# Two cross-attention layers, each followed by a routed mixture-of-experts layer

A Trainium2 kernel in raw Bass, and a series of changes to it. Each change is traced through the code, then its result is given.

The kernel runs 4096 tokens of width 256 through two cross-attention layers over 64 context keys; layer 0 feeds experts with a fixed capacity, and layer 1 feeds top-2 experts. For each layer `attention_setup` folds the query and key weights into M and the value and output weights into N, and each product is evacuated from PSUM as a high part on Scalar and a low part on Vector. `attention` then runs a software pipeline over 32 token tiles, with `t` from -8 to `NT + 4`, in which M is built at `t` -8 to -5 and N at `t` -4 to -1. SBUF buffers sit at fixed KiB offsets of one arena, and stages reuse each other's bytes. Every order between engines is an explicit semaphore count, and semaphores shared by both layers are waited on above the base that layer 0 left.

## The inputs

The reference program's inputs, by name, type and shape:

~~~text
x: float32 [4, 1024, 256]
ctx_768: float32 [4, 64, 192]
mask_BxS2_bk0: bool [4, 64]
L0_xattn_W_q: float32 [256, 512]
L0_xattn_W_k: float32 [192, 512]
L0_xattn_W_v: float32 [192, 512]
L0_xattn_W_o: float32 [512, 256]
L0_xattn_b_o: float32 [256]
L0_ffn_Wr: float32 [256, 8]
L0_ffn_W1: float32 [8, 256, 1024]
L0_ffn_W2: float32 [8, 1024, 256]
L1_xattn_w_q: float32 [256, 1024]
L1_xattn_w_k: float32 [192, 1024]
L1_xattn_w_v: float32 [192, 1024]
L1_xattn_w_o: float32 [1024, 256]
L1_xattn_b_o: float32 [256]
L1_ffn_Wg: float32 [256, 8]
L1_ffn_W11: float32 [8, 256, 512]
L1_ffn_W12: float32 [8, 256, 512]
L1_ffn_W2: float32 [8, 512, 256]
~~~

## The kernel

This version passes the check below. Parts that the changes do not touch are left out, as marked.

~~~python
from contextlib import ExitStack
import numpy as np
import concourse.bass as bass
import concourse.mybir as mybir
from concourse.alu_op_type import AluOpType as ALU
F32 = mybir.dt.float32
F32R = mybir.dt.float32r
BF16 = mybir.dt.bfloat16
I32 = mybir.dt.int32
U8 = mybir.dt.uint8
ACT = mybir.ActivationFunctionType
AX = mybir.AxisListType
P = 128
B, SEQ, D = 4, 1024, 256
TOK = B * SEQ
NT = TOK // P
KC = D // P
KEYS, CTX, DH = 64, 192, 64
CP = CTX // 2
E = 8
EPS = 1e-5
BIG = -3.3895313892515355e38
G = 4
CAP = int(1.25 * TOK / E)
# ... lines 25 to 28 left out
ROOM = TOK + T1
IDLE_ROW = E * ROOM
D1_ROWS = IDLE_ROW + T1
NT1 = (2 * TOK + E * (T1 - 1)) // T1
META = 4
DW = D + META
def is_int(v):
    return isinstance(v, (int, np.integer))
def wait(eng, sem, value):
    if not is_int(value) or value > 0:
        eng.wait_ge(sem, value)
class Chain:
    def __init__(self, eng, sem, round_, n):
        self.eng, self.sem, self.base, self.n, self.j = eng, sem, round_ * n, n, 0
    def __call__(self, ins):
        self.j += 1
        ins.then_inc(self.sem, 1)
        self.eng.wait_ge(self.sem, self.base + self.j)
    def end(self):
        assert self.j == self.n, (self.j, self.n)
class Steps:
    def __init__(self, eng, sem, start, steps, need=wait):
        self.eng, self.sem, self.start, self.steps, self.need, self.j = eng, sem, start, list(steps), need, 0
    def add_wait(self, sem, value):
        self.steps.insert(0, (sem, value))
    def more(self, n, hold=()):
        while n > 0 and self.steps:
            if isinstance(self.steps[0], tuple) and any(self.steps[0][0] is s for s in hold):
                return
            s = self.steps.pop(0)
            if isinstance(s, tuple):
                self.need(self.eng, *s)
                continue
            if self.j:
                self.need(self.eng, self.sem, self.start + self.j)
            s().then_inc(self.sem, 1)
            self.j += 1
            n -= 1
class Stage:
    pass
def counted(base):
    def need(eng, sem, value):
        if not is_int(value) or value > 0:
            eng.wait_ge(sem, base.get(sem, 0) + value)
    return need
class Program:
    def __init__(self, nc):
        self.nc = nc
        self.keep = ExitStack()
        self.shared = {}
    def sb(self, name, shape, dt=F32):
        return self.keep.enter_context(self.nc.sbuf_tensor(name, shape, dt))
    def at(self, kib, name, shape, dt=F32):
        size = int(np.prod(shape[1:])) * mybir.dt.size(dt)
        assert int(kib * 1024) % 32 == 0 and kib * 1024 + size <= ARENA * 1024, (name, kib, size)
        return self.nc.alloc_sbuf_tensor_at(name, shape, dt, offset=self.arena + int(kib * 1024))
    def sem(self, name):
        return self.nc.alloc_semaphore(name=name)
    def both(self, name):
        if name not in self.shared:
            self.shared[name] = self.sem(name)
        return self.shared[name]
ARENA = 172
HALF = 1 / 16
def constants(p, ins):
    p.arena = p.nc.sbuf_base + -p.nc.sbuf_base % 512
    pad = p.arena - (p.nc.sbuf_base + -p.nc.sbuf_base % 32)
    p.keep.enter_context(p.nc.sbuf_tensor("arena", [P, ARENA * 256 + pad // 4], F32))
# ... lines 97 to 114 left out
    p.psum = p.keep.enter_context(p.nc.psum_tensor("psum", [P, 8, 512], F32))
# ... lines 116 to 119 left out
    st = Stage()
    def loads(e):
        for q in range(4):
            t = slice(q * NT // 4, (q + 1) * NT // 4)
            e.dma_start(p.x[:, t, 0:D], ins["x"].rearrange("(t p) d -> p t d", p=P)[:, t, :]).then_inc(p.s_x[q], 16)
        e.wait_ge(p.s_zero, 1)
        for q in range(E):
            e.dma_start(p.d0[q * CAP:(q + 1) * CAP, :].rearrange("(p r) d -> p (r d)", p=P),
                        p.zero[:, :]).then_inc(p.s_zeroed, 16)
            r0, n = E * CAP + q * SEQ // 2, SEQ // 2
            e.dma_start(p.d0[r0:r0 + n, :].rearrange("(p r) d -> p (r d)", p=P),
                        p.zero[:, 0:n // P * D]).then_inc(p.s_zeroed, 16)
        e.dma_start(p.d1[IDLE_ROW:IDLE_ROW + T1, :].rearrange("(p r) d -> p (r d)", p=P),
                    p.zero[:, 0:T1 // P * DW]).then_inc(p.s_zeroed, 16)
        e.dma_start(p.out[TOK:TOK + T1, :].rearrange("(p r) d -> p (r d)", p=P),
                    p.zero[:, 0:T1 // P * D]).then_inc(p.s_zeroed, 16)
    def gpsimd(e):
        e.memset(p.ident[:, :], 0.0).then_inc(p.s_const, 1)
        e.memset(p.ones_b[:, :], 1.0).then_inc(p.s_const, 1)
        e.memset(p.half[:, :], -0.5).then_inc(p.s_const, 1)
        e.wait_ge(p.s_const, 3)
        e.affine_select(out=p.ident[:, :], in_=p.ident[:, :], compare_op=ALU.not_equal, fill=1.0,
                        base=0, pattern=[[-1, P]], channel_multiplier=1).then_inc(p.s_sel, 1)
        e.affine_select(out=p.below[:, :], in_=p.ones_b[:, :], compare_op=ALU.is_gt, fill=0.0,
                        base=0, pattern=[[1, P]], channel_multiplier=-1).then_inc(p.s_sel, 1)
        e.iota(p.iota_i[:, :], pattern=[[P, NT]], base=0, channel_multiplier=1).then_inc(p.s_sel, 1)
    def vector(e):
        e.memset(p.zero[:, :], 0.0).then_inc(p.s_zero, 1)
        for j in range(E):
            e.memset(p.expert8[:, :, j:j + 1], float(j)).then_inc(p.s_vec, 1)
            e.memset(p.first8[:, :, j:j + 1], float(E - j)).then_inc(p.s_vec, 1)
        e.wait_ge(p.s_sel, 3)
        e.tensor_copy(p.token[:, :], p.iota_i[:, :]).then_inc(p.s_vec, 1)
        e.tensor_copy(p.first_head[:, 0:KEYS], p.ones_b[0:1, 0:KEYS]).then_inc(p.s_head, 1)
        e.tensor_scalar(p.first_head[:, KEYS:P], p.ones_b[0:1, KEYS:P], 0.0, None, ALU.mult).then_inc(p.s_head, 1)
    st.loads, st.gpsimd, st.vector = loads, gpsimd, vector
    return st
ZEROED = 16 * (2 * E + 2)
VECTOR = 2 * E + 1
def attention_setup(p, layer, ins, base, before):
    H = 8 if layer == 0 else 16
    PR, W, INNER = H // 2, H * KEYS, H * DH
    NB = W // 512
    n = f"L{layer}_"
    at = lambda kib, name, *shape: p.at(kib, n + name, *shape)
    if layer == 0:
        m_hi, m_lo = (at(k, x, [P, B, KC, W], F32R) for k, x in ((0, "m_hi"), (16, "m_lo")))
        n_hi, n_lo = (at(k, x, [P, B, PR, D], F32R) for k, x in ((32, "n_hi"), (48, "n_lo")))
        masked = at(64, "masked", [1, B, W], BF16)
        ctxT = at(98, "ctxT", [CP, 2, B * KEYS])
        wk, wv = (at(k, x, [CP, 2, INNER]) for k, x in ((100, "wk"), (104, "wv")))
        wqT = at(108, "wqT", [P, PR, D])
        kT, vd = at(112, "kT", [P, PR, B * KEYS]), at(120, "vd", [P, PR, B, P])
        wo = at(128, "wo", [P, PR, D])
        bo = at(132, "bo", [1, D])
        bo_hi, bo_lo = (at(k, x, [1, D], F32R) for k, x in ((133, "bo_hi"), (134, "bo_lo")))
        keep_u = at(135, "keep_u", [P, B * KEYS], U8)
        keep = at(136, "keep", [P, B, 1, KEYS])
    else:
        m_hi, m_lo = (at(k, x, [P, B, KC, W], F32R) for k, x in ((0, "m_hi"), (32, "m_lo")))
        bo = at(80, "bo", [1, D])
        bo_hi, bo_lo = (at(k, x, [1, D], F32R) for k, x in ((81, "bo_hi"), (162, "bo_lo")))
        n_hi, n_lo = (at(k, x, [P, B, PR, D], F32R) for k, x in ((82, "n_hi"), (114, "n_lo")))
        kv = at(0, "kv", [P, 2 * PR, B * KEYS])
        ctxT = at(151, "ctxT", [CP, 2, B * KEYS])
        wk, wv = (at(k, x, [CP, 2, INNER]) for k, x in ((153, "wk"), (161, "wv")))
        kT = at(98, "kT", [P, PR, B * KEYS])
        wqT = at(106, "wqT", [P, PR, D])
        vd = at(146, "vd", [P, PR, B, P])
        wo = at(164, "wo", [P, PR, D])
        masked = None
    s_w, s_wo, s_zero, s_kv, s_kvc = (p.both(x) for x in ("ctx_wk_loaded", "wo_loaded", "vd_zero", "kv", "kv_copied"))
    s_m, s_mhi, s_mlo = (p.both(x) for x in ("m", "m_hi", "m_lo"))
    s_n, s_nhi, s_nlo = (p.both(x) for x in ("n", "n_hi", "n_lo"))
    s_wv, s_wq, s_next = (p.both(x) for x in ("wv_loaded", "wq_loaded", "next_row_set"))
# ... lines 195 to 197 left out
    else:
        s_kvst, s_k, s_v = (p.sem(n + x) for x in ("kv_stored", "k_loaded", "v_loaded"))
    need = counted(base)
    ps = p.psum
    RING_M = 4
    N_BANK, RING_N = 4, 3
    UNITS = 2 * PR // 4
    KV_BANKS = (0, 1, 2, 3) if layer == 0 else (5, 7)
    def kv_ps(j):
        return ps[:, KV_BANKS[j % len(KV_BANKS)], 0:B * KEYS]
    def m_bank(j, h):
        return (j + 2) % RING_M * 2 + h
    def m_ps(j):
        return ps[:, m_bank(j, 0):m_bank(j, 0) + 2, 0:B * KEYS].rearrange("p h (b k) -> p h b k", b=B)
    def m_to(t, j):
        r, c = j // KC, j % KC
        return t[:, :, c, r * P:(r + 1) * P].rearrange("p b (h k) -> p h b k", h=2)
    def n_ps(j):
        return ps[:, N_BANK + j % RING_N, 0:D]
    def context_loads(e):
        if layer == 0:
            e.dma_start(keep_u[:, :], ins["mask"].to_broadcast([P, B * KEYS])).then_inc(s_keep_u, 16)
        else:
            e.wait_ge(p.s_zeroed, ZEROED)
        e.dma_start(ctxT[:, :, :], ins["ctxT"].rearrange("(c p) k -> p c k", p=CP)).then_inc(s_w, 16)
        e.dma_start(wk[:, :, :], ins[f"wk{layer}"].rearrange("(c p) n -> p c n", p=CP)).then_inc(s_w, 16)
        e.dma_start(wv[:, :, :], ins[f"wv{layer}"].rearrange("(c p) n -> p c n", p=CP)).then_inc(s_wv, 16)
    def kv_store(e):
        for j in range(2):
            need(e, s_kvc, (j + 1) * PR)
            e.dma_start(p.kv1[j, :, :], kv[:, j * PR:(j + 1) * PR, :].rearrange("p r k -> p (r k)")).then_inc(s_kvst, 16)
    def loads(e):
        if layer == 1:
            e.wait_ge(before.s_w1lo, E)
            e.wait_ge(before.s_w2lo, E)
            e.wait_ge(before.s_up, before.UPS * (E - 1))
            e.wait_ge(s_kvst, 32)
            e.dma_start(kT[:, :, :].rearrange("p r k -> p (r k)"), p.kv1[0, :, :]).then_inc(s_k, 16)
        e.dma_start(wqT[:, :, :], ins[f"wqT{layer}"].rearrange("(r p) d -> p r d", p=P)).then_inc(s_wq, 16)
    def v_loads(e):
        need(e, s_zero, 1)
        for h in range(2):
            q = slice(h * DH, (h + 1) * DH)
            e.dma_start(vd[q, :, :, h * KEYS:(h + 1) * KEYS].rearrange("p r b k -> p (r b) k"),
                        p.kv1[1, q, :].rearrange("p (n k) -> p n k", k=KEYS)).then_inc(s_v, 16)
    def late_loads(e):
        if layer == 1:
            for h in range(2):
                e.wait_ge(before.s_st[h], 16 * E)
            e.wait_ge(before.s_rlo, 2 * E)
            e.wait_ge(before.s_sthi, 16 * 2 * E)
            e.wait_ge(before.s_stlo, 16 * 2 * E)
        e.dma_start(wo[:, :, :], ins[f"wo{layer}"].rearrange("(r p) d -> p r d", p=P)).then_inc(s_wo, 16)
        e.dma_start(bo[:, :], ins[f"bo{layer}"]).then_inc(s_bo, 16)
        e.dma_start(p.wr[layer][:, :, :], ins[f"wr{layer}"].rearrange("(c p) e -> p c e", p=P)).then_inc(s_wr, 16)
    def gpsimd(e):
        if layer == 1:
            e.wait_ge(before.s_up, before.UPS * E)
        e.memset(vd[:, :, :, :], 0.0).then_inc(s_zero, 1)
        if layer == 1:
            e.wait_ge(before.s_rlo, 2 * E)
            e.wait_ge(before.s_sthi, 16 * 2 * E)
            e.wait_ge(before.s_stlo, 16 * 2 * E)
    def tensor_kv(e, before_rows=None):
        need(e, s_w, 32)
        if layer == 1:
            before_rows.need(e, before_rows.s_xfTc, NT)
        for j in range(2 * PR):
            if j == PR:
                need(e, s_wv, 16)
            w, r = (wk, j) if j < PR else (wv, j - PR)
            need(e, s_kvc, j - len(KV_BANKS) + 1)
            for c in range(2):
                mm = e.matmul(kv_ps(j), w[:, c, r * P:(r + 1) * P], ctxT[:, c, :], start=(c == 0), stop=(c == 1))
            mm.then_inc(s_kv, 1)
        need(e, s_kvc, 2 * PR)
    def scalar_kv(e):
        for j in range(2 * PR):
            need(e, s_kv, j + 1)
            e.activation(kv[:, j, :], kv_ps(j), ACT.Copy, scale=DH ** -0.5 if j < PR else 1.0).then_inc(s_kvc, 1)
    def tensor_m(e, i):
        if i == 0:
            need(e, s_wq, 16)
            if layer == 1:
                e.wait_ge(s_k, 16)
                e.wait_ge(before.s_y, before.YS)
        for j in range(i * UNITS, (i + 1) * UNITS):
            need(e, s_mlo, j - RING_M + 1)
            r, c = j // KC, j % KC
            for h in range(2):
                q = slice(h * DH, (h + 1) * DH)
                mm = e.matmul(ps[:, m_bank(j, h), 0:B * KEYS], wqT[q, r, c * P:(c + 1) * P], kT[q, r, :],
                              start=True, stop=True)
            mm.then_inc(s_m, 1)
    def tensor_n(e, b):
        if b == 0:
            need(e, s_wo, 16)
            need(e, s_bohi, 2)
            e.wait_ge(p.s_head, 2)
            if layer == 1:
                e.wait_ge(s_v, 16 * 2)
            need(e, s_mlo, st.MS - 2)
        for r in range(PR):
            need(e, s_nlo, b * PR + r - RING_N + 1)
            o = n_ps(b * PR + r)
            mm = e.matmul(o, vd[:, r, b, :], wo[:, r, :], start=True, stop=(r > 0))
            if r == 0:
                e.matmul(o, p.first_head[:, :], bo_hi[:, :], start=False, stop=False)
                mm = e.matmul(o, p.first_head[:, :], bo_lo[:, :], start=False, stop=True)
            mm.then_inc(s_n, 1)
    def scalar_m(e, i):
        for j in range(i * UNITS, (i + 1) * UNITS):
            need(e, s_m, j + 1)
            e.activation(m_to(m_hi, j), m_ps(j), ACT.Copy).then_inc(s_mhi, 1)
    def scalar_n(e, b):
        for r in range(PR):
            need(e, s_n, b * PR + r + 1)
            e.activation(n_hi[:, b, r, :], n_ps(b * PR + r), ACT.Copy).then_inc(s_nhi, 1)
    def vector(e):
# ... lines 317 to 320 left out
            e.tensor_copy(keep[:, :, 0, :], keep_u[:, :].rearrange("p (b k) -> p b k", b=B)).then_inc(s_keep, 1)
            e.wait_ge(s_keep, 1)
        if layer == 0:
            for j in range(2 * PR):
                need(e, s_kv, j + 1)
                if j < PR:
                    e.scalar_tensor_tensor(kT[:, j, :], kv_ps(j), DH ** -0.5, keep[:, :, 0, :].rearrange("p b k -> p (b k)"),
                                           ALU.mult, ALU.mult).then_inc(s_kvc, 1)
                else:
                    need(e, s_zero, 1)
                    for h in range(2):
                        q = slice(h * DH, (h + 1) * DH)
                        cp = e.tensor_copy(vd[q, j - PR, :, h * KEYS:(h + 1) * KEYS],
                                           kv_ps(j)[q, :].rearrange("p (b k) -> p b k", b=B))
                    cp.then_inc(s_kvc, 1)
        if layer == 0:
            for b in range(B):
                e.tensor_scalar(masked[:, b, :].rearrange("p (h k) -> p h k", h=H),
                                keep[0:1, b, :, :].to_broadcast([1, H, KEYS]),
                                -BIG, BIG, ALU.mult, ALU.add).then_inc(s_masked, 1)
    def vector_bias(e):
# ... lines 342 to 345 left out
    def vector_m(e, i):
        for j in range(i * UNITS, (i + 1) * UNITS):
            need(e, s_mhi, j + 1)
            e.tensor_tensor(m_to(m_lo, j), m_ps(j), m_to(m_hi, j).bitcast(F32), ALU.subtract).then_inc(s_mlo, 1)
        if i == 3:
            vector_bias(e)
    def vector_n(e, b):
        for r in range(PR):
            need(e, s_nhi, b * PR + r + 1)
            e.tensor_tensor(n_lo[:, b, r, :], n_ps(b * PR + r), n_hi[:, b, r, :].bitcast(F32),
                            ALU.subtract).then_inc(s_nlo, 1)
    st = Stage()
    st.v_loads = v_loads
    st.context_loads, st.loads, st.late_loads, st.gpsimd, st.vector = context_loads, loads, late_loads, gpsimd, vector
    st.tensor_kv, st.scalar_kv, st.kv_store = tensor_kv, scalar_kv, kv_store
    st.s_kvst = s_kvst if layer == 1 else None
    st.tensor_m, st.tensor_n, st.scalar_m, st.scalar_n, st.vector_m, st.vector_n = \
        tensor_m, tensor_n, scalar_m, scalar_n, vector_m, vector_n
    st.m_hi, st.m_lo, st.n_hi, st.n_lo, st.masked = m_hi, m_lo, n_hi, n_lo, masked
    st.s_m, st.s_mlo, st.s_n, st.s_nlo, st.s_wr, st.s_next = s_m, s_mlo, s_n, s_nlo, s_wr, s_next
    st.s_masked = s_masked if layer == 0 else None
    st.MS, st.NS = 2 * PR, B * PR
    st.need = need
    st.done = {s_w: 32, s_wo: 16, s_zero: 1, s_kv: 2 * PR, s_kvc: 2 * PR, s_m: st.MS, s_mhi: st.MS, s_mlo: st.MS,
               s_n: st.NS, s_nhi: st.NS, s_nlo: st.NS, s_wv: 16, s_wq: 16, s_next: E, s_bo: 16, s_wr: 16, s_bohi: 2}
    return st
def attention(p, layer, ins, setup, base, before):
    ps = p.psum
    m_hi, m_lo, n_hi, n_lo, masked, wr = setup.m_hi, setup.m_lo, setup.n_hi, setup.n_lo, setup.masked, p.wr[layer]
    H = 8 if layer == 0 else 16
    CH = 1 if layer == 0 else 2
    RA = 5 if layer == 0 else 12
    NR = 18 if layer == 0 else 24
    PR, W = H // 2, H * KEYS
    NB = W // 512
    TC = T1 // P
    n = f"L{layer}_"
    GROUPS = [(a, a + G) for a in range(0, NT - G, G)] + [(NT - 4, NT - 2), (NT - 2, NT)]
    FIRST, LAST = -8, NT + 5
    LAG = 10 if layer == 0 else 9
    RING = 12
# ... lines 387 to 418 left out
    else:
# ... lines 420 to 426 left out
        num_i = small("num_i", [P, NT1], I32)
        base_row = small("base", [P, 1, E])
        first = small("first", [P, NT1, 1])
        ra, rb = (small(x, [P, NT1, 1]) for x in ("ra", "rb"))
        tail_i = small("tail_i", [P, E], I32)
        assert place["next"] <= 160
        zero = at(160, "zero", [P, TC * DW])
        s_num, s_tb, s_tab, s_tail, s_zero = (p.sem(n + x) for x in ("number", "table_steps", "table", "tails_zeroed", "zero"))
        got = at(64, "got", [P, G, D])
    S = p.both
    need = counted(base)
    s_got, s_cmb = [S(f"gathered{j}") for j in range(G)], S("combined")
    s_bn1, s_ag1, s_bn2, s_ag2 = S("stats1"), S("mean_var1"), S("stats2"), S("mean_var2")
    s_eps, s_rs, s_nb2 = S("var_eps"), S("rstd"), S("neg_mean2")
    s_xn, s_xT, s_xThi, s_xTlo = S("xn"), S("xT"), S("xT_hi"), S("xT_lo")
    s_sim, s_mx, s_exp, s_rcp, s_p = (S(x) for x in ("scores", "max", "exp", "reciprocal", "prob"))
    s_pT, s_pThi, s_pTlo, s_out, s_res = (S(x) for x in ("pT", "pT_hi", "pT_lo", "output", "residual"))
    s_xf, s_xfT, s_xfTc, s_lgp, s_lg = (S(x) for x in ("xf", "xfT", "xfT_copied", "logits", "logits_copied"))
    s_route, s_rexp, s_pos, s_posr = (S(x) for x in ("routing", "route_exp", "ranks", "ranks_copied"))
    s_scat, s_store = [S(f"scattered{j}") for j in range(RING)], [S(f"x_stored{j}") for j in range(4)]
    s_const = S("own_rows")
    S_BANK, T_BANK, O_BANK, X_BANK = 0, 4, 6, 7
    RANK0 = 256
    LOGITS = slice(RANK0 + (G + 1) * E, RANK0 + (G + 2) * E)
# ... lines 451 to 453 left out
    def scores_ps(t):
        return flat(ps[:, S_BANK + (t % 2) * NB:S_BANK + (t % 2 + 1) * NB, :])
    def pT_ps():
        return flat(ps[:, T_BANK:T_BANK + NB, :])
    def cnt(t):
        return max(0, min(t + 1, NT))
    def rank_iter(g):
        a, b = GROUPS[g]
        return b + 3 if b - a == G else b + 2
# ... lines 463 to 467 left out
    def scattered_at(t):
        return [u for u in range(NT - 4) if t == min(u + LAG, NT + 1)] + \
            {NT + 2: [NT - 4, NT - 3], NT + 4: [NT - 2, NT - 1]}.get(t, [])
    def routed(u):
        return NR * (1 + [a <= u < b for a, b in GROUPS].index(True))
    def pair(t):
        return 0 if ok(t - 1) else 1, 2 if ok(t + 6) else 1
    def nrs(t):
        return sum(1 for v in range(FIRST, t + 1) if ok(v - 1) or ok(v + 6))
    def rows2(u):
        return stage[:, u % RING, :] if layer == 0 else p.x[:, u, 0:D]
    def sync(e):
        if layer == 1:
            out_t = p.out[0:TOK, :].rearrange("(t p) d -> p t d", p=P)
            for t in range(NT):
                need(e, s_res, t + 1)
                e.dma_start(out_t[:, t, :], p.x[:, t, 0:D]).then_inc(s_store[t % 4], 16)
    def tails(e):
        need(e, s_zero, 1)
        need(e, s_tab, 1)
        for j in range(E):
# ... lines 489 to 495 left out
    def x_stored(e):
        for j in range(4):
            need(e, s_store[j], 16 * NT // 4)
    def tensor(e):
        e.wait_ge(p.s_sel, 3)
        for t in iters:
            if ok(t + 8) and t < -4:
                setup.tensor_m(e, t + 8)
            if -4 <= t < 0:
                setup.tensor_n(e, t + 4)
            if t == -3:
                setup.need(e, setup.s_mlo, setup.MS)
                if layer == 0:
                    e.wait_ge(setup.s_masked, B)
            if t == 0:
                setup.need(e, setup.s_nlo, setup.NS)
# ... lines 512 to 567 left out
            if g is not None:
                N = GROUPS[g][1] - GROUPS[g][0]
# ... lines 570 to 578 left out
    def scalar(e):
        for t in iters:
            if ok(t + 8) and t < -4:
                setup.scalar_m(e, t + 8)
            if -4 <= t < 0:
                setup.scalar_n(e, t + 4)
            if ok(t):
                need(e, s_pT, t + 1)
# ... lines 587 to 598 left out
            if ok(t + 2):
# ... lines 600 to 602 left out
                for h in range(H):
                    last = e.activation(prob[q][:, h * KEYS:(h + 1) * KEYS], scores_ps(t)[:, h * KEYS:(h + 1) * KEYS],
                                        ACT.Exp, bias=nmx[:, q, h, :], accum_out=sm[:, q, h, :])
                last.then_inc(s_exp, 1)
# ... lines 607 to 615 left out
    def gpsimd(e):
        def scatter(u):
            need(e, s_route, routed(u))
            need(e, s_xf, u + 1)
            for c in range(CH):
                dst = p.d0 if layer == 0 else p.d1
                idx = p.row0[:, u:u + 1] if layer == 0 else row1[:, u, c:c + 1]
                src = rows2(u) if layer == 0 else p.x[:, u, :]
                e.indirect_dma_start(dst[:, :], bass.IndirectOffsetOnAxis(ap=idx, axis=0),
                                     src, None).then_inc(s_scat[u % RING], 16)
        if layer == 1:
            for h in range(2):
                e.wait_ge(before.s_st[h], 16 * E)
        for t in iters:
            if ok(t + 1):
                q = (t + 1) % 2
                need(e, s_rcp, t + 2)
                pr = prob[q][:, :].rearrange("p (h k) -> p h k", h=H)
                e.tensor_tensor(pr, pr, rc[:, q, :, :].to_broadcast([P, H, KEYS]), ALU.mult).then_inc(s_p, 1)
            if layer == 1 and t == 1:
                setup.need(e, setup.s_n, setup.NS)
                e.iota(num_i[:, :], pattern=[[1, NT1]], base=0, channel_multiplier=0).then_inc(s_num, 1)
            if layer == 1 and ok(t + 8):
                need(e, s_cmb, cnt(t + 4))
                e.indirect_dma_start(got[:, t % G, :], None, p.d0[:, :],
                                     bass.IndirectOffsetOnAxis(ap=p.row0[:, t + 8:t + 9], axis=0)).then_inc(s_got[t % G], 16)
            if layer == 0 and t == LAG:
                e.wait_ge(p.s_zeroed, ZEROED)
            if t < NT - 1:
                for u in scattered_at(t):
                    scatter(u)
            if ok(t - 1) or ok(t + 6):
                lo, hi = pair(t)
                i = t % 4
                need(e, s_ag2, cnt(t - 1))
                need(e, s_ag1, cnt(t + 6))
                e.tensor_scalar(ve[:, i, lo:hi], mv[:, i, lo:hi, 1], EPS, None, ALU.add).then_inc(s_eps, 1)
                need(e, s_eps, nrs(t))
                e.tensor_tensor(rs[:, i, lo:hi], ve[:, i, lo:hi], p.half[:, lo:hi], ALU.pow).then_inc(s_rs, 1)
                if ok(t - 1):
                    need(e, s_rs, nrs(t))
                    e.tensor_scalar(nb2[:, i:i + 1], mv[:, i, 0, 0:1], -1.0, rs[:, i, 0:1],
                                    ALU.mult, ALU.mult).then_inc(s_nb2, 1)
            if t >= NT - 1:
                for u in scattered_at(t):
                    scatter(u)
    def routing(e, g):
        a, b = GROUPS[g]
        N = b - a
        bc = [P, N, E]
        TT, TS, STT, RED = e.tensor_tensor, e.tensor_scalar, e.scalar_tensor_tensor, e.tensor_reduce
        v = lambda x: x[:, 0:N, :]
        wide = lambda x: x.to_broadcast(bc)
        l = lg[:, (g % 2) * G:(g % 2) * G + N, :]
        gs = slice(a, b)
        o1 = oh[:, 0:N, 0, :]
        top = v(f1) if layer == 0 else p.x[:, gs, D + 3:D + 4]
# ... lines 673 to 761 left out
    def vector(e):
# ... lines 763 to 767 left out
        need(e, s_const, 1)
        setup.need(e, setup.s_next, E)
        todo = []
        per = 3 if layer == 0 else 4
        for t in iters:
            if ok(t + 8) and t < -4:
                setup.vector_m(e, t + 8)
            if -4 <= t < 0:
                setup.vector_n(e, t + 4)
            if t == 1 and layer == 1:
                e.memset(zero[:, :], 0.0).then_inc(s_zero, 1)
            if ok(t + 1):
                q = (t + 1) % 2
# ... lines 781 to 790 left out
            if g is not None:
                N = GROUPS[g][1] - GROUPS[g][0]
# ... lines 793 to 800 left out
            def more(k):
                k = 2 * NR if t >= NT else k
                while todo and k > 0:
                    g, s = todo[0]
                    before = s.j
                    s.more(k, (s_rexp, s_posr) if t < rank_iter(g) else (s_posr,) if t == rank_iter(g) else ())
                    k -= s.j - before
                    if s.j < NR:
                        return
                    todo.pop(0)
# ... lines 811 to 818 left out
                need(e, s_pThi, t + 1)
                e.tensor_tensor(flat(pT_lo[:, :, :]), pT_ps(), flat(pT_hi[:, :, :]).bitcast(F32),
                                ALU.subtract).then_inc(s_pTlo, 1)
            if ok(t - 1):
                need(e, s_bn2, t)
                e.bn_aggr(mv[:, t % 4, 0, :], stats[:, t % 2, 0, :]).then_inc(s_ag2, 1)
            x6 = p.x[:, t + 6, 0:D] if ok(t + 6) else None
            if ok(t + 6) and layer == 1:
                need(e, s_got[(t + 6) % G], 16 * ((t + 6) // G + 1))
                e.scalar_tensor_tensor(x6, got[:, (t + 6) % G, :], p.factor0[:, t + 6:t + 7], x6,
                                       ALU.mult, ALU.add).then_inc(s_cmb, 1)
            more(per - 2)
            if ok(t + 6) and layer == 0 and (t + 6) % (NT // 4) == 0:
                e.wait_ge(p.s_x[(t + 6) // (NT // 4)], 16)
            if ok(t + 6):
                need(e, s_cmb, t + 7 if layer == 1 else 0)
                e.bn_stats(stats[:, t % 2, 1, :], x6).then_inc(s_bn1, 1)
            more(1)
            if ok(t + 6):
# ... lines 838 to 856 left out
    st = Stage()
    st.sync, st.tensor, st.scalar, st.gpsimd, st.vector = sync, tensor, scalar, gpsimd, vector
    st.tails, st.rows_landed, st.x_stored, st.need = tails, rows_landed, x_stored, need
    st.s_out, st.s_sim, st.s_lg, st.s_posr, st.s_xfTc = s_out, s_sim, s_lg, s_posr, s_xfTc
    st.s_tab = s_tab if layer == 1 else None
    st.GROUPS = len(GROUPS)
    st.done = {s: NT for s in (s_bn1, s_ag1, s_bn2, s_ag2, s_nb2, s_xn, s_xT, s_xThi, s_xTlo, s_sim, s_mx, s_exp, s_rcp, s_p,
                               s_pT, s_pThi, s_pTlo, s_out, s_res, s_xf, s_xfT, s_xfTc, s_lgp, s_lg)}
    st.done |= {s: nrs(LAST) for s in (s_eps, s_rs)}
    st.done |= {s: len(GROUPS) for s in (s_rexp, s_pos, s_posr)}
    st.done |= {s_scat[r]: 16 * CH * len(range(r, NT, RING)) for r in range(RING)}
    st.done |= {s_route: NR * len(GROUPS), s_const: 1}
    return st
def experts_capacity(p, ins, setup, rows_from):
    ps = p.psum
    FC, TC = F0 // P, CAP // P
    HALVES = ((0, 3), (3, 2))
# ... lines 874 to 885 left out
    S = lambda name: p.sem(n + name)
    s_w1, s_w2, s_x = S("w1_loaded"), S("w2_loaded"), S("x_loaded")
    s_w1hi, s_w1lo, s_w2hi, s_w2lo, s_used = S("w1_hi"), S("w1_lo"), S("w2_hi"), S("w2_lo"), S("weights_used")
    s_xT, s_xThi, s_xTlo, s_up = S("xT"), S("xT_hi"), S("xT_lo"), S("up")
    s_hhi, s_hlo, s_dn, s_y, s_st = S("h_hi"), S("h_lo"), S("down"), S("y_copied"), [S("y_stored0"), S("y_stored1")]
    s_raw, s_rhi, s_rlo = [S("raw_loaded0"), S("raw_loaded1")], S("raw_hi"), S("raw_lo")
    s_sthi, s_stlo = S("raw_hi_stored"), S("raw_lo_stored")
    w1_d = ins["w1"].rearrange("e (c p) f -> p e c f", p=P)
    w2_d = ins["w2"].rearrange("e (m p) d -> p e m d", p=P)
    rows = p.d0[0:E * CAP, :].rearrange("(e c p) d -> p e c d", p=P, c=TC)
    UP_BANK, Y_BANK = 0, 6
    X_BANK = 0
# ... lines 898 to 905 left out
    def load_w1(q, e):
        wait(q, s_w1lo, e)
        q.dma_start(w1[:, :, :], w1_d[:, e, :, :]).then_inc(s_w1, 16)
    def load_w2(q, e):
        wait(q, s_w2lo, e)
        q.dma_start(w2[:, :, :], w2_d[:, e, :, :]).then_inc(s_w2, 16)
    def load_x(q, e):
        wait(q, s_xT, TC * e)
        q.dma_start(xin[:, :, :], rows[:, e, :, :]).then_inc(s_x, 16)
    def load_raw(q, e, j):
        wait(q, s_rlo, 2 * e + j - 1)
        q.dma_start(raw[:, j, :].rearrange("p (c f) -> p c f", c=KC),
                    ins[("w11", "w12")[j]][e, :, :].rearrange("(c p) f -> p c f", p=P)).then_inc(s_raw[j], 16)
    def store_raw(q, e, j):
        q.wait_ge(s_rhi, 2 * e + j + 1)
        q.dma_start(p.up1[e, :, j, 0, :], raw_hi[:, :].bitcast(F32)).then_inc(s_sthi, 16)
        q.wait_ge(s_rlo, 2 * e + j + 1)
        q.dma_start(p.up1[e, :, j, 1, :], raw_lo[:, :].bitcast(F32)).then_inc(s_stlo, 16)
    def sync(q, kv_store, late, later):
        setup.need(q, setup.s_nlo, setup.NS)
        load_w1(q, 0)
        load_w2(q, 0)
        rows_from.need(q, rows_from.s_out, NT)
        for j in range(2):
            load_raw(q, 0, j)
        rows_from.rows_landed(q)
        load_x(q, 0)
        kv_store(q)
        load_w1(q, 1)
        load_w2(q, 1)
        for e in range(E):
            if e + 1 < E:
                load_x(q, e + 1)
            else:
                late(q)
            store_raw(q, e, 0)
            if e + 2 < E:
                load_w1(q, e + 2)
            if e + 1 < E:
                load_raw(q, e + 1, 0)
            store_raw(q, e, 1)
            if e == E - 1:
                later(q)
            if e + 2 < E:
                load_w2(q, e + 2)
            if e + 1 < E:
                load_raw(q, e + 1, 1)
            for h, (c0, cn) in enumerate(HALVES):
                q.wait_ge(s_y, TC * e + c0 + cn)
                q.dma_start(rows[:, e, c0:c0 + cn, :], y[:, h, 0:cn, :]).then_inc(s_st[h], 16)
    def transposes(q, e):
        q.wait_ge(s_x, 16 * (e + 1))
# ... lines 958 to 963 left out
    def tensor(q):
# ... lines 965 to 981 left out
        def down(e, par, h):
# ... lines 983 to 986 left out
            for c in range(cn):
                i = TC * e + c0 + c
                wait(q, s_y, i - 1)
                bank = ps[:, Y_BANK + (c0 + c + par) % 2, 0:D]
                k = 0
# ... lines 992 to 1012 left out
        def split_w2(e, par):
            q.wait_ge(s_w2, 16 * (e + 1))
            q.activation(w2_hi[par][:, :, :], w2[:, :, :], ACT.Copy).then_inc(s_w2hi, 1)
# ... lines 1016 to 1050 left out
    def vector(q):
        def split_w(e, par):
            q.wait_ge(s_w1hi, e + 1)
            q.tensor_tensor(w1_lo[par][:, :, :], w1[:, :, :], w1_hi[par][:, :, :].bitcast(F32),
                            ALU.subtract).then_inc(s_w1lo, 1)
# ... lines 1056 to 1068 left out
        def outputs(e, par, h):
            c0, cn = HALVES[h]
            wait(q, s_st[h], 16 * e)
            for c in range(cn):
                q.wait_ge(s_dn, TC * e + c0 + c + 1)
                if not is_int(e):
                    q.sem_inc(p.s_land, 1)
                q.tensor_copy(y[:, h, c, :], ps[:, Y_BANK + (c0 + c + par) % 2, 0:D]).then_inc(s_y, 1)
        split_w(0, 0)
        split_x(0)
# ... lines 1079 to 1088 left out
    def gpsimd(q):
        def split_w(e, par):
            q.wait_ge(s_w2hi, e + 1)
            q.tensor_tensor(w2_lo[par][:, :, :], w2[:, :, :], w2_hi[par][:, :, :].bitcast(F32),
                            ALU.subtract).then_inc(s_w2lo, 1)
        def split_raw(e, j):
            wait(q, s_rhi, 2 * e + j + 1)
            wait(q, s_stlo, 16 * (2 * e + j))
            q.tensor_tensor(raw_lo[:, :], raw[:, j, :], raw_hi[:, :].bitcast(F32),
                            ALU.subtract).then_inc(s_rlo, 1)
        split_w(0, 0)
        def body(e, par):
            split_raw(e, 0)
            if not is_int(e) or e < E - 1:
                split_w(e + 1, 1 - par)
            split_raw(e, 1)
        pairs(q, body)
# ... lines 1106 to 1111 left out
def experts_top2(p, ins, rows_from):
    ps = p.psum
    FC, TC = F1 // P, T1 // P
    NM = 6
# ... lines 1116 to 1127 left out
    S = lambda name: p.sem(n + name)
# ... lines 1129 to 1132 left out
    UP_BANK, X_BANK, Y_BANK = 0, 4, 6
# ... lines 1134 to 1136 left out
    def nth(i):
        return (i + 2) // 2 if is_int(i) else (i + 2) >> 1
# ... lines 1139 to 1146 left out
    def land(eng, i):
        if not is_int(i):
            eng.sem_inc(p.s_land, 1)
    def sync(q):
        def expert(i):
            return q.value_load(p.tab[0:1, 1, i:i + 1] if is_int(i) else p.tab[0:1, 1, bass.ds(i, 1)], min_val=0, max_val=E - 1)
        def changed(i):
            return q.value_load(p.tab[0:1, 2, i:i + 1] if is_int(i) else p.tab[0:1, 2, bass.ds(i, 1)], min_val=0, max_val=1)
        def load_up(i, par):
            e = expert(i)
            new = None if is_int(i) and i < 2 else changed(i)
            wait(q, s_up, FC * (i - 1))
            land(q, i)
            q.dma_start(up_w[:, par, :, :, :, :].rearrange("p j w c f -> p (j w c f)").bitcast(F32),
                        up_d[e, :, :], cond=new).then_inc(s_w[par], 16)
        def load_w2(i, par):
            e = expert(i)
            new = None if is_int(i) and i < 2 else changed(i)
            wait(q, s_w2lo, i - 1)
            land(q, i)
            q.dma_start(w2[:, par, :, :], w2_d[:, e, :, :], cond=new).then_inc(s_w2[par], 16)
        def load_x(i, par):
            r = q.value_load(p.tab[0:1, 0, i:i + 1] if is_int(i) else p.tab[0:1, 0, bass.ds(i, 1)], min_val=0, max_val=IDLE_ROW)
            wait(q, s_mt, NM * (i - 1))
            wait(q, s_xT, i - 1)
            land(q, i)
            q.dma_start(xin[:, par, :, :],
                        d1[bass.ds(r, T1), :].rearrange("(c p) d -> p c d", p=P)).then_inc(s_x[par], 16)
        q.wait_ge(rows_from.s_tab, 2)
        rows_from.need(q, rows_from.s_sim, NT)
        load_up(0, 0)
        load_w2(0, 0)
        rows_from.rows_landed(q)
        load_x(0, 0)
        def body(i, par, last):
            if not last:
                load_up(i + 1, 1 - par)
                load_x(i + 1, 1 - par)
                load_w2(i + 1, 1 - par)
        tiles_loop(q, body)
    def tensor(q):
# ... lines 1188 to 1195 left out
        def down(i, par):
            wait(q, s_w2lo, i + 1)
            wait(q, s_hlo, (i + 1) * FC)
            for c in range(TC):
                wait(q, s_y, TC * i + c - 1)
                k = 0
                for m in range(FC):
# ... lines 1203 to 1207 left out
        def body(i, par, last):
            q.wait_ge(s_xTlo, i + 1)
            q.wait_ge(s_w[par], 16 * nth(i))
            for m in range(FC):
                wait(q, s_hf, i * FC + m - 3)
# ... lines 1213 to 1232 left out
        def split_w2(i, par):
            q.wait_ge(s_w2[par], 16 * nth(i))
            wait(q, s_dn, TC * (i - 1))
            q.activation(w2_hi[:, par, :, :], w2[:, par, :, :], ACT.Copy).then_inc(s_w2hi, 1)
        def split_x(i, par):
            q.wait_ge(s_xT, i + 1)
            q.activation(xT_hi[:, :, :], ps[:, X_BANK:X_BANK + KC, 0:T1], ACT.Copy).then_inc(s_xThi, 1)
# ... lines 1240 to 1259 left out
    def vector(q):
        def hidden_lo(i, par, m):
            q.wait_ge(s_hhi, i * FC + m + 1)
            q.tensor_tensor(h_lo[:, par, m, :], hf[:, m, :], h_hi[:, par, m, :].bitcast(F32),
                            ALU.subtract).then_inc(s_hlo, 1)
# ... lines 1265 to 1272 left out
        def meta(i, par):
            m = lambda j: xin[:, par, :, D + j:D + j + 1]
            own_i = p.own[:, i:i + 1, 0] if is_int(i) else p.own[:, bass.ds(i, 1), 0]
            TT, STT = q.tensor_tensor, q.scalar_tensor_tensor
# ... lines 1277 to 1284 left out
        def outputs(i, par):
            for c in range(TC):
                wait(q, s_dn, TC * i + c + 1)
                wait(q, s_mt, NM * (i + 1))
                q.tensor_scalar(y[:, par, c, :], ps[:, Y_BANK + c, 0:D], wt[:, par, c, :], None,
                                ALU.mult).then_inc(s_y, 1)
        def body(i, par, last):
            small = meta(i, par)
# ... lines 1293 to 1317 left out
    def gpsimd(q):
        def add(i, par):
            wait(q, s_add, 16 * TC * i)
            for c in range(TC):
                wait(q, s_y, TC * i + c + 1)
                land(q, i)
                q.indirect_dma_start(p.out[:, :], bass.IndirectOffsetOnAxis(ap=dest[:, par, c, :], axis=0),
                                     y[:, par, c, :], None, compute_op=ALU.add).then_inc(s_add, 16)
        def body(i, par, last):
            if not is_int(i) or i > 0:
                add(i - 1, 1 - par)
            if last:
                add(i, par)
        rows_from.x_stored(q)
        tiles_loop(q, body)
        q.wait_ge(s_add, 16 * TC * NT1)
    st = Stage()
    st.sync, st.tensor, st.scalar, st.gpsimd, st.vector = sync, tensor, scalar, gpsimd, vector
    return st
def build(nc, ins, out):
    p = Program(nc)
    p.out = out
    p.d0 = nc.dram_tensor("rows0", [D0_ROWS, D], F32, kind="Internal").ap()
    p.d1 = nc.dram_tensor("rows1", [D1_ROWS, DW], F32, kind="Internal").ap()
    p.kv1 = nc.dram_tensor("kv1", [2, P, 8 * B * KEYS], F32, kind="Internal").ap()
    p.up1 = nc.dram_tensor("up1", [E, P, 2, 2, KC * F1], F32, kind="Internal").ap()
# ... lines 1344 to 1346 left out
    att0 = attention(p, 0, ins, setup0, {}, None)
    exp0 = experts_capacity(p, ins, setup0, att0)
    setup1 = attention_setup(p, 1, ins, setup0.done, exp0)
    att1 = attention(p, 1, ins, setup1, att0.done, exp0)
    exp1 = experts_top2(p, ins, att1)
    with nc.Block() as block:
        @block.sync
        def _(e):
            setup0.context_loads(e)
            setup0.loads(e)
            setup0.late_loads(e)
            first.loads(e)
            setup1.context_loads(e)
            exp0.sync(e, setup1.kv_store, setup1.loads, setup1.v_loads)
            setup1.late_loads(e)
            att1.sync(e)
            exp1.sync(e)
        @block.tensor
        def _(e):
            setup0.tensor_kv(e)
            att0.tensor(e)
            setup1.tensor_kv(e, att0)
            exp0.tensor(e)
            att1.tensor(e)
            exp1.tensor(e)
        @block.scalar
        def _(e):
            att0.scalar(e)
            exp0.scalar(e, setup1.scalar_kv, setup1.s_kvst)
            att1.scalar(e)
            att1.tails(e)
            exp1.scalar(e)
        @block.vector
        def _(e):
            first.vector(e)
            setup0.vector(e)
            att0.vector(e)
            exp0.vector(e)
            setup1.vector(e)
            att1.vector(e)
            exp1.vector(e)
        @block.gpsimd
        def _(e):
            first.gpsimd(e)
            setup0.gpsimd(e)
            att0.gpsimd(e)
            exp0.gpsimd(e)
            setup1.gpsimd(e)
            att1.gpsimd(e)
            exp1.gpsimd(e)
    p.keep.close()
def kernel(x, ctx_768, mask_BxS2_bk0, L0_xattn_W_q, L0_xattn_W_k, L0_xattn_W_v, L0_xattn_W_o, L0_xattn_b_o,
# ... lines 1399 to 1403 left out
    arrays = {
        "x": a(x).reshape(TOK, D),
        "ctxT": a(a(ctx_768).reshape(B * KEYS, CTX).T),
        "mask": a(mask_BxS2_bk0).reshape(1, B * KEYS),
        "wqT0": a(a(L0_xattn_W_q).T), "wk0": a(L0_xattn_W_k), "wv0": a(L0_xattn_W_v), "wo0": a(L0_xattn_W_o),
        "bo0": a(L0_xattn_b_o).reshape(1, D),
# ... lines 1410 to 1415 left out
    ins = {name: nc.dram_tensor("in_" + name, v.shape, mybir.dt.from_np(v.dtype), kind="ExternalInput").ap()
           for name, v in arrays.items()}
    out = nc.dram_tensor("out", (TOK + T1, D), F32, kind="ExternalOutput").ap()
# ... lines 1419 to 1422 left out
~~~

## The check

Each version is built for the chip and then run in the instruction-level simulator with its race detector on. The run must end, and the outputs must be finite and agree with the reference within bounds. A version can fail by a data race (a PSUM bank conflict among them), a semaphore race, a deadlock, NaN or inf, wrong values, a read of memory that it has not written, or a refusal by the build. The simulator fills memory that was never written with NaN and refuses most reads of bytes that still belong to an earlier tile.

## Change 1, to the kernel above

~~~diff
--- before.py
+++ after.py
@@ -205,10 +205,8 @@
     KV_BANKS = (0, 1, 2, 3) if layer == 0 else (5, 7)
     def kv_ps(j):
         return ps[:, KV_BANKS[j % len(KV_BANKS)], 0:B * KEYS]
-    def m_bank(j, h):
-        return (j + 2) % RING_M * 2 + h
     def m_ps(j):
-        return ps[:, m_bank(j, 0):m_bank(j, 0) + 2, 0:B * KEYS].rearrange("p h (b k) -> p h b k", b=B)
+        return ps[:, j % RING_M, :].rearrange("p (h b k) -> p h b k", h=2, b=B)
     def m_to(t, j):
         r, c = j // KC, j % KC
         return t[:, :, c, r * P:(r + 1) * P].rearrange("p b (h k) -> p h b k", h=2)
@@ -234,12 +232,6 @@
             e.wait_ge(s_kvst, 32)
             e.dma_start(kT[:, :, :].rearrange("p r k -> p (r k)"), p.kv1[0, :, :]).then_inc(s_k, 16)
         e.dma_start(wqT[:, :, :], ins[f"wqT{layer}"].rearrange("(r p) d -> p r d", p=P)).then_inc(s_wq, 16)
-    def v_loads(e):
-        need(e, s_zero, 1)
-        for h in range(2):
-            q = slice(h * DH, (h + 1) * DH)
-            e.dma_start(vd[q, :, :, h * KEYS:(h + 1) * KEYS].rearrange("p r b k -> p (r b) k"),
-                        p.kv1[1, q, :].rearrange("p (n k) -> p n k", k=KEYS)).then_inc(s_v, 16)
     def late_loads(e):
         if layer == 1:
             for h in range(2):
@@ -247,13 +239,19 @@
             e.wait_ge(before.s_rlo, 2 * E)
             e.wait_ge(before.s_sthi, 16 * 2 * E)
             e.wait_ge(before.s_stlo, 16 * 2 * E)
+            for h in range(2):
+                q = slice(h * DH, (h + 1) * DH)
+                for r in range(PR):
+                    e.dma_start(vd[q, r, :, h * KEYS:(h + 1) * KEYS],
+                                p.kv1[1, q, r * B * KEYS:(r + 1) * B * KEYS].rearrange("p (b k) -> p b k", b=B)).then_inc(s_v, 16)
         e.dma_start(wo[:, :, :], ins[f"wo{layer}"].rearrange("(r p) d -> p r d", p=P)).then_inc(s_wo, 16)
         e.dma_start(bo[:, :], ins[f"bo{layer}"]).then_inc(s_bo, 16)
         e.dma_start(p.wr[layer][:, :, :], ins[f"wr{layer}"].rearrange("(c p) e -> p c e", p=P)).then_inc(s_wr, 16)
     def gpsimd(e):
         if layer == 1:
             e.wait_ge(before.s_up, before.UPS * E)
-        e.memset(vd[:, :, :, :], 0.0).then_inc(s_zero, 1)
+        for h in range(2):
+            e.memset(vd[h * DH:(h + 1) * DH, :, :, (1 - h) * KEYS:(2 - h) * KEYS], 0.0).then_inc(s_zero, 1)
         if layer == 1:
             e.wait_ge(before.s_rlo, 2 * E)
             e.wait_ge(before.s_sthi, 16 * 2 * E)
@@ -280,13 +278,12 @@
             need(e, s_wq, 16)
             if layer == 1:
                 e.wait_ge(s_k, 16)
-                e.wait_ge(before.s_y, before.YS)
         for j in range(i * UNITS, (i + 1) * UNITS):
             need(e, s_mlo, j - RING_M + 1)
             r, c = j // KC, j % KC
             for h in range(2):
                 q = slice(h * DH, (h + 1) * DH)
-                mm = e.matmul(ps[:, m_bank(j, h), 0:B * KEYS], wqT[q, r, c * P:(c + 1) * P], kT[q, r, :],
+                mm = e.matmul(ps[:, j % RING_M, h * B * KEYS:(h + 1) * B * KEYS], wqT[q, r, c * P:(c + 1) * P], kT[q, r, :],
                               start=True, stop=True)
             mm.then_inc(s_m, 1)
     def tensor_n(e, b):
@@ -294,9 +291,10 @@
             need(e, s_wo, 16)
             need(e, s_bohi, 2)
             e.wait_ge(p.s_head, 2)
+            need(e, s_zero, 2)
             if layer == 1:
-                e.wait_ge(s_v, 16 * 2)
-            need(e, s_mlo, st.MS - 2)
+                e.wait_ge(s_v, 16 * 2 * PR)
+                e.wait_ge(before.s_y, before.YS)
         for r in range(PR):
             need(e, s_nlo, b * PR + r - RING_N + 1)
             o = n_ps(b * PR + r)
@@ -327,7 +325,6 @@
                     e.scalar_tensor_tensor(kT[:, j, :], kv_ps(j), DH ** -0.5, keep[:, :, 0, :].rearrange("p b k -> p (b k)"),
                                            ALU.mult, ALU.mult).then_inc(s_kvc, 1)
                 else:
-                    need(e, s_zero, 1)
                     for h in range(2):
                         q = slice(h * DH, (h + 1) * DH)
                         cp = e.tensor_copy(vd[q, j - PR, :, h * KEYS:(h + 1) * KEYS],
@@ -355,7 +352,6 @@
             e.tensor_tensor(n_lo[:, b, r, :], n_ps(b * PR + r), n_hi[:, b, r, :].bitcast(F32),
                             ALU.subtract).then_inc(s_nlo, 1)
     st = Stage()
-    st.v_loads = v_loads
     st.context_loads, st.loads, st.late_loads, st.gpsimd, st.vector = context_loads, loads, late_loads, gpsimd, vector
     st.tensor_kv, st.scalar_kv, st.kv_store = tensor_kv, scalar_kv, kv_store
     st.s_kvst = s_kvst if layer == 1 else None
@@ -366,7 +362,7 @@
     st.s_masked = s_masked if layer == 0 else None
     st.MS, st.NS = 2 * PR, B * PR
     st.need = need
-    st.done = {s_w: 32, s_wo: 16, s_zero: 1, s_kv: 2 * PR, s_kvc: 2 * PR, s_m: st.MS, s_mhi: st.MS, s_mlo: st.MS,
+    st.done = {s_w: 32, s_wo: 16, s_zero: 2, s_kv: 2 * PR, s_kvc: 2 * PR, s_m: st.MS, s_mhi: st.MS, s_mlo: st.MS,
                s_n: st.NS, s_nhi: st.NS, s_nlo: st.NS, s_wv: 16, s_wq: 16, s_next: E, s_bo: 16, s_wr: 16, s_bohi: 2}
     return st
 def attention(p, layer, ins, setup, base, before):
@@ -921,7 +917,7 @@
         q.dma_start(p.up1[e, :, j, 0, :], raw_hi[:, :].bitcast(F32)).then_inc(s_sthi, 16)
         q.wait_ge(s_rlo, 2 * e + j + 1)
         q.dma_start(p.up1[e, :, j, 1, :], raw_lo[:, :].bitcast(F32)).then_inc(s_stlo, 16)
-    def sync(q, kv_store, late, later):
+    def sync(q, kv_store, late):
         setup.need(q, setup.s_nlo, setup.NS)
         load_w1(q, 0)
         load_w2(q, 0)
@@ -944,8 +940,6 @@
             if e + 1 < E:
                 load_raw(q, e + 1, 0)
             store_raw(q, e, 1)
-            if e == E - 1:
-                later(q)
             if e + 2 < E:
                 load_w2(q, e + 2)
             if e + 1 < E:
@@ -1357,7 +1351,7 @@
             setup0.late_loads(e)
             first.loads(e)
             setup1.context_loads(e)
-            exp0.sync(e, setup1.kv_store, setup1.loads, setup1.v_loads)
+            exp0.sync(e, setup1.kv_store, setup1.loads)
             setup1.late_loads(e)
             att1.sync(e)
             exp1.sync(e)
~~~

The change packs each M unit's two matmuls into one PSUM bank of four, moves the `s_y` wait to `tensor_n`, zeroes only the off-diagonal halves of `vd`, and loads the rest in `late_loads`. Two things are to be checked: whether a unit's two `tensor_m` matmuls, reading different partition halves, may write one bank unseparated, and whether `tensor_n`'s waits cover every write that fills `vd`.

A unit of `tensor_m` issues two matmuls, `q` at partitions 0 to 63 and 64 to 127, into one bank `j % RING_M`, with no wait between. The Trainium skill (PSUM — Partial Sum Buffer) leaves ordering row tiles on a bank to software, so this is a fault. It lies behind `need(e, s_kvc, 2 * PR)`, eight counted Vector evacuations queued after `e.wait_ge(p.s_sel, 3)`, which needs `iota` finished.

`tensor_n` waits for `s_zero` 2, and the diagonal halves are covered by `s_kvc` in layer 0 and `s_v` 256 in layer 1.

The memsets in layer 0's `gpsimd` follow `iota` directly, so they are met first. The second starts at partition 64. Core k serves the k-th sixteen partitions of each instruction, and consecutive instructions are no barrier between cores (the Trainium skill, GPSIMD Engine Reference). In `iota` core 4 writes partitions 64 to 79; in the second memset core 0 does. Pool's last wait, `e.wait_ge(p.s_const, 3)`, precedes `iota`, so both cores may write those partitions at once, which the check counts as a data race.

Verdict: it fails with a data race.

Result: the version failed with a data race.

~~~text
RaceCondition: Serialization hazard (Pool instruction with Q7 core 4 writing SBUF partitions 64-79 then Pool instruction with Q7 core 0 writing SBUF partitions 64-79): the earlier instruction is Pool instruction #11 and engine Pool is only synchronized with Pool instructions through #7 when the current instruction issues; two Q7 cores both reading, or both writing, the same 16 SBUF partitions at the same time can corrupt data and hang the Pool engine (seen on trn2 hardware). Make the Pool engine wait for the earlier instruction's completion before it issues the current one.
Earlier instruction:
I-12846 :  PL Iota out=[dt.int32@iota_i_set:[[32, 128], [1, 32]]] pattern=[[128, 32]] base=0 channel_multiplier=1  update:S[const_select]++1
Current instruction:
[cut]
~~~

## Change 2, to the kernel above

~~~diff
--- before.py
+++ after.py
@@ -205,10 +205,8 @@
     KV_BANKS = (0, 1, 2, 3) if layer == 0 else (5, 7)
     def kv_ps(j):
         return ps[:, KV_BANKS[j % len(KV_BANKS)], 0:B * KEYS]
-    def m_bank(j, h):
-        return (j + 2) % RING_M * 2 + h
     def m_ps(j):
-        return ps[:, m_bank(j, 0):m_bank(j, 0) + 2, 0:B * KEYS].rearrange("p h (b k) -> p h b k", b=B)
+        return ps[:, j % RING_M, :].rearrange("p (h b k) -> p h b k", h=2, b=B)
     def m_to(t, j):
         r, c = j // KC, j % KC
         return t[:, :, c, r * P:(r + 1) * P].rearrange("p b (h k) -> p h b k", h=2)
@@ -234,12 +232,6 @@
             e.wait_ge(s_kvst, 32)
             e.dma_start(kT[:, :, :].rearrange("p r k -> p (r k)"), p.kv1[0, :, :]).then_inc(s_k, 16)
         e.dma_start(wqT[:, :, :], ins[f"wqT{layer}"].rearrange("(r p) d -> p r d", p=P)).then_inc(s_wq, 16)
-    def v_loads(e):
-        need(e, s_zero, 1)
-        for h in range(2):
-            q = slice(h * DH, (h + 1) * DH)
-            e.dma_start(vd[q, :, :, h * KEYS:(h + 1) * KEYS].rearrange("p r b k -> p (r b) k"),
-                        p.kv1[1, q, :].rearrange("p (n k) -> p n k", k=KEYS)).then_inc(s_v, 16)
     def late_loads(e):
         if layer == 1:
             for h in range(2):
@@ -247,6 +239,12 @@
             e.wait_ge(before.s_rlo, 2 * E)
             e.wait_ge(before.s_sthi, 16 * 2 * E)
             e.wait_ge(before.s_stlo, 16 * 2 * E)
+            need(e, s_zero, 1)
+            for h in range(2):
+                q = slice(h * DH, (h + 1) * DH)
+                for r in range(PR):
+                    e.dma_start(vd[q, r, :, h * KEYS:(h + 1) * KEYS],
+                                p.kv1[1, q, r * B * KEYS:(r + 1) * B * KEYS].rearrange("p (b k) -> p b k", b=B)).then_inc(s_v, 16)
         e.dma_start(wo[:, :, :], ins[f"wo{layer}"].rearrange("(r p) d -> p r d", p=P)).then_inc(s_wo, 16)
         e.dma_start(bo[:, :], ins[f"bo{layer}"]).then_inc(s_bo, 16)
         e.dma_start(p.wr[layer][:, :, :], ins[f"wr{layer}"].rearrange("(c p) e -> p c e", p=P)).then_inc(s_wr, 16)
@@ -280,13 +278,12 @@
             need(e, s_wq, 16)
             if layer == 1:
                 e.wait_ge(s_k, 16)
-                e.wait_ge(before.s_y, before.YS)
         for j in range(i * UNITS, (i + 1) * UNITS):
             need(e, s_mlo, j - RING_M + 1)
             r, c = j // KC, j % KC
             for h in range(2):
                 q = slice(h * DH, (h + 1) * DH)
-                mm = e.matmul(ps[:, m_bank(j, h), 0:B * KEYS], wqT[q, r, c * P:(c + 1) * P], kT[q, r, :],
+                mm = e.matmul(ps[:, j % RING_M, h * B * KEYS:(h + 1) * B * KEYS], wqT[q, r, c * P:(c + 1) * P], kT[q, r, :],
                               start=True, stop=True)
             mm.then_inc(s_m, 1)
     def tensor_n(e, b):
@@ -295,8 +292,8 @@
             need(e, s_bohi, 2)
             e.wait_ge(p.s_head, 2)
             if layer == 1:
-                e.wait_ge(s_v, 16 * 2)
-            need(e, s_mlo, st.MS - 2)
+                e.wait_ge(s_v, 16 * 2 * PR)
+                e.wait_ge(before.s_y, before.YS)
         for r in range(PR):
             need(e, s_nlo, b * PR + r - RING_N + 1)
             o = n_ps(b * PR + r)
@@ -355,7 +352,6 @@
             e.tensor_tensor(n_lo[:, b, r, :], n_ps(b * PR + r), n_hi[:, b, r, :].bitcast(F32),
                             ALU.subtract).then_inc(s_nlo, 1)
     st = Stage()
-    st.v_loads = v_loads
     st.context_loads, st.loads, st.late_loads, st.gpsimd, st.vector = context_loads, loads, late_loads, gpsimd, vector
     st.tensor_kv, st.scalar_kv, st.kv_store = tensor_kv, scalar_kv, kv_store
     st.s_kvst = s_kvst if layer == 1 else None
@@ -921,7 +917,7 @@
         q.dma_start(p.up1[e, :, j, 0, :], raw_hi[:, :].bitcast(F32)).then_inc(s_sthi, 16)
         q.wait_ge(s_rlo, 2 * e + j + 1)
         q.dma_start(p.up1[e, :, j, 1, :], raw_lo[:, :].bitcast(F32)).then_inc(s_stlo, 16)
-    def sync(q, kv_store, late, later):
+    def sync(q, kv_store, late):
         setup.need(q, setup.s_nlo, setup.NS)
         load_w1(q, 0)
         load_w2(q, 0)
@@ -944,8 +940,6 @@
             if e + 1 < E:
                 load_raw(q, e + 1, 0)
             store_raw(q, e, 1)
-            if e == E - 1:
-                later(q)
             if e + 2 < E:
                 load_w2(q, e + 2)
             if e + 1 < E:
@@ -1357,7 +1351,7 @@
             setup0.late_loads(e)
             first.loads(e)
             setup1.context_loads(e)
-            exp0.sync(e, setup1.kv_store, setup1.loads, setup1.v_loads)
+            exp0.sync(e, setup1.kv_store, setup1.loads)
             setup1.late_loads(e)
             att1.sync(e)
             exp1.sync(e)
~~~

The change gives each M unit one PSUM bank instead of two, moves the `s_y` wait from `tensor_m` to `tensor_n`, and loads `vd` per head pair in `late_loads`. Two things are to be checked: whether the two `tensor_m` matmuls of a unit, on different partition halves of `wqT` and `kT`, may share a bank, and whether banks 0 to 3 are free without the earlier `s_y` wait.

Unit `j` writes bank `j % RING_M`: the `h = 0` matmul takes columns 0 to 255, the `h = 1` matmul columns 256 to 511. Their stationary slices of `wqT` start at partitions 0 and 64 and hold 64 rows each, so they are two row tiles of the PE array. Each slice has 128 columns, so both outputs span all 128 partitions of the bank. No wait stands between the two calls, and only the second carries `then_inc(s_m, 1)`. The Trainium skill (PSUM — Partial Sum Buffer) says that writes of different row tiles of one tiling mode to one bank and quadrant collide unless software orders them; separate columns do not help.

The wait for `before.s_y` stood under `if layer == 1:`, so its move leaves layer 0 alone. There banks 0 to 3 were last used by `tensor_kv`, which ends with `need(e, s_kvc, 2 * PR)`, all eight products evacuated.

Bank 0 is thus free when unit 0 of layer 0 starts after `need(e, s_wq, 16)`. Its second matmul then writes bank 0 unordered with its first, which is a data race.

Verdict: it fails with a data race.

Result: the version failed with a data race.

~~~text
PsumBankConflict: PSUM bank conflict (core 0): PE WRITE(psum) and the earlier PE WRITE(psum) both use PSUM bank 0, partitions 0-31, and nothing orders them: the earlier instruction is PE instruction #17 and engine PE is only synchronized with PE instructions through #16. PSUM collision: two Tensor Engine matmuls from different row tiles (stationary operands at SBUF partitions 0 and 64, tiling mode 64x128) write the same PSUM bank quadrant (partitions 0-127 and 0-127) without ordering. The PE array runs different row tiles of one tiling mode concurrently; on trn2 this is NRT error 1004 (PSUM_COLLISION) at 4 or more fp32 columns per matmul and silently wrong sums at 1-2 columns. Order the two with a semaphore wait, or put them on different banks. (neuron-cc's scheduler fences such pairs, in a pass concourse does not run; Tile serializes the accesses to each PSUM bank.)
[cut]
~~~

## Change 3, to the kernel above

~~~diff
--- before.py
+++ after.py
@@ -234,12 +234,6 @@
             e.wait_ge(s_kvst, 32)
             e.dma_start(kT[:, :, :].rearrange("p r k -> p (r k)"), p.kv1[0, :, :]).then_inc(s_k, 16)
         e.dma_start(wqT[:, :, :], ins[f"wqT{layer}"].rearrange("(r p) d -> p r d", p=P)).then_inc(s_wq, 16)
-    def v_loads(e):
-        need(e, s_zero, 1)
-        for h in range(2):
-            q = slice(h * DH, (h + 1) * DH)
-            e.dma_start(vd[q, :, :, h * KEYS:(h + 1) * KEYS].rearrange("p r b k -> p (r b) k"),
-                        p.kv1[1, q, :].rearrange("p (n k) -> p n k", k=KEYS)).then_inc(s_v, 16)
     def late_loads(e):
         if layer == 1:
             for h in range(2):
@@ -247,6 +241,12 @@
             e.wait_ge(before.s_rlo, 2 * E)
             e.wait_ge(before.s_sthi, 16 * 2 * E)
             e.wait_ge(before.s_stlo, 16 * 2 * E)
+            need(e, s_zero, 1)
+            for h in range(2):
+                q = slice(h * DH, (h + 1) * DH)
+                for r in range(PR):
+                    e.dma_start(vd[q, r, :, h * KEYS:(h + 1) * KEYS],
+                                p.kv1[1, q, r * B * KEYS:(r + 1) * B * KEYS].rearrange("p (b k) -> p b k", b=B)).then_inc(s_v, 16)
         e.dma_start(wo[:, :, :], ins[f"wo{layer}"].rearrange("(r p) d -> p r d", p=P)).then_inc(s_wo, 16)
         e.dma_start(bo[:, :], ins[f"bo{layer}"]).then_inc(s_bo, 16)
         e.dma_start(p.wr[layer][:, :, :], ins[f"wr{layer}"].rearrange("(c p) e -> p c e", p=P)).then_inc(s_wr, 16)
@@ -295,7 +295,7 @@
             need(e, s_bohi, 2)
             e.wait_ge(p.s_head, 2)
             if layer == 1:
-                e.wait_ge(s_v, 16 * 2)
+                e.wait_ge(s_v, 16 * 2 * PR)
             need(e, s_mlo, st.MS - 2)
         for r in range(PR):
             need(e, s_nlo, b * PR + r - RING_N + 1)
@@ -355,7 +355,6 @@
             e.tensor_tensor(n_lo[:, b, r, :], n_ps(b * PR + r), n_hi[:, b, r, :].bitcast(F32),
                             ALU.subtract).then_inc(s_nlo, 1)
     st = Stage()
-    st.v_loads = v_loads
     st.context_loads, st.loads, st.late_loads, st.gpsimd, st.vector = context_loads, loads, late_loads, gpsimd, vector
     st.tensor_kv, st.scalar_kv, st.kv_store = tensor_kv, scalar_kv, kv_store
     st.s_kvst = s_kvst if layer == 1 else None
@@ -921,7 +920,7 @@
         q.dma_start(p.up1[e, :, j, 0, :], raw_hi[:, :].bitcast(F32)).then_inc(s_sthi, 16)
         q.wait_ge(s_rlo, 2 * e + j + 1)
         q.dma_start(p.up1[e, :, j, 1, :], raw_lo[:, :].bitcast(F32)).then_inc(s_stlo, 16)
-    def sync(q, kv_store, late, later):
+    def sync(q, kv_store, late):
         setup.need(q, setup.s_nlo, setup.NS)
         load_w1(q, 0)
         load_w2(q, 0)
@@ -944,8 +943,6 @@
             if e + 1 < E:
                 load_raw(q, e + 1, 0)
             store_raw(q, e, 1)
-            if e == E - 1:
-                later(q)
             if e + 2 < E:
                 load_w2(q, e + 2)
             if e + 1 < E:
@@ -1357,7 +1354,7 @@
             setup0.late_loads(e)
             first.loads(e)
             setup1.context_loads(e)
-            exp0.sync(e, setup1.kv_store, setup1.loads, setup1.v_loads)
+            exp0.sync(e, setup1.kv_store, setup1.loads)
             setup1.late_loads(e)
             att1.sync(e)
             exp1.sync(e)
~~~

The change removes `v_loads` and fills layer 1's `vd` from `late_loads` instead, with one DMA per half and head pair in place of one per half. Two things are to be checked: whether each copy into `vd` follows both the `gpsimd` memset and the last use of those bytes by `experts_capacity`, and whether `tensor_n`'s count on `s_v` equals the sum of all the copies' increments.

Layer 1's `gpsimd` memsets the whole of `vd` and counts it on `s_zero`, the shared `vd_zero`. `setup0.done` holds 1 for that semaphore, so `need(e, s_zero, 1)` in `late_loads` waits for 2, which includes layer 1's memset. All copies are issued below that line. Above it stand waits for `s_st[h]` at 128 for both halves, `s_rlo` at 16, and `s_sthi` and `s_stlo` at 256: eight experts' rows are stored and sixteen raw blocks are split and stored, so `experts_capacity` is finished. The memset waits for `before.s_up` and is queued behind the Pool work of `experts_capacity`; neither needs `late_loads`, so no circle closes. The source is complete too, since `loads`, earlier on the sync queue, waits for `s_kvst` 32, both stores.

Two halves times `PR` = 8 pairs make sixteen DMAs of 16, or 256, and `tensor_n` waits for `16 * 2 * PR` = 256. `s_v` is layer 1's own semaphore and starts at zero. Copy `(h, r)` takes source columns `r * 256` to `r * 256 + 255`, the order in which `kv_store` wrote them. Together the copies fill every diagonal block, and the zeros remain elsewhere.

Verdict: it passes the check.

Result: the version passed the check.

## Change 4, on top of change 3

~~~diff
--- before.py
+++ after.py
@@ -432,6 +432,7 @@
         zero = at(160, "zero", [P, TC * DW])
         s_num, s_tb, s_tab, s_tail, s_zero = (p.sem(n + x) for x in ("number", "table_steps", "table", "tails_zeroed", "zero"))
         got = at(64, "got", [P, G, D])
+        got_first = at(142, "got_first", [P, G, D])
     S = p.both
     need = counted(base)
     s_got, s_cmb = [S(f"gathered{j}") for j in range(G)], S("combined")
@@ -636,7 +637,10 @@
                 e.iota(num_i[:, :], pattern=[[1, NT1]], base=0, channel_multiplier=0).then_inc(s_num, 1)
             if layer == 1 and ok(t + 8):
                 need(e, s_cmb, cnt(t + 4))
-                e.indirect_dma_start(got[:, t % G, :], None, p.d0[:, :],
+                if t == G - 8:
+                    setup.need(e, setup.s_m, setup.MS)
+                to = got_first if t + 8 < G else got
+                e.indirect_dma_start(to[:, t % G, :], None, p.d0[:, :],
                                      bass.IndirectOffsetOnAxis(ap=p.row0[:, t + 8:t + 9], axis=0)).then_inc(s_got[t % G], 16)
             if layer == 0 and t == LAG:
                 e.wait_ge(p.s_zeroed, ZEROED)
@@ -824,7 +828,7 @@
             x6 = p.x[:, t + 6, 0:D] if ok(t + 6) else None
             if ok(t + 6) and layer == 1:
                 need(e, s_got[(t + 6) % G], 16 * ((t + 6) // G + 1))
-                e.scalar_tensor_tensor(x6, got[:, (t + 6) % G, :], p.factor0[:, t + 6:t + 7], x6,
+                e.scalar_tensor_tensor(x6, (got_first if t + 6 < G else got)[:, (t + 6) % G, :], p.factor0[:, t + 6:t + 7], x6,
                                        ALU.mult, ALU.add).then_inc(s_cmb, 1)
             more(per - 2)
             if ok(t + 6) and layer == 0 and (t + 6) % (NT // 4) == 0:
~~~

The change sends layer 1's first `G` gathers to a new buffer `got_first` at 142 KiB and makes `gpsimd` wait for `setup.s_m` before the first gather into `got`. Two things are to be checked: whether `got_first`'s bytes, which `n_lo` also covers, have no other live use from first gather to last read, and whether `setup.s_m` can reach `setup.MS` while `gpsimd` waits.

`got_first` holds 4 x 256 fp32, 142 to 146 KiB. `n_lo` starts at 114 with 8 KiB per `b`, so the overlap is `n_lo[:, 3, 4:8, :]`. Gathers 0 to 3 write at `t` -8 to -5. Before them the gpsimd queue waits for `before.s_up`, `s_rlo` 16, `s_sthi` and `s_stlo` 256 and both `s_st[h]` 128, so `experts_capacity` has stored everything. Vector reads the slots at `t` -6 to -3, each after `s_got` 16. At `t = -3` its `bn_stats` waits for `s_cmb` 4, all four reads, and `vector_n(e, 3)` follows at `t = -1` on the same queue. The bytes have one use until then.

The wait for `setup.s_m` stands at `t = G - 8`, which is -4, behind `s_cmb` at `cnt(0)` = 1. Vector issues that combine at `t = -6`, after `vector_m(e, 2)` has split units 8 to 11. PE's units 12 to 15 ask for `s_mlo` 9 to 12, which those splits give. The other waits of `tensor_m`, on `s_wq`, `s_k` and `before.s_y`, count loads and Vector copies, so all 16 units complete and gpsimd proceeds.

Verdict: it passes the check.

Result: the version passed the check.
